# A change to a kernel

A Trainium2 kernel in Tile for eight cores. Each change is traced through the code before it is run; then its result is given, and at the end why.

## The inputs

From the reference program:

~~~python
kernel_name = 'mk_xattn_ffn_d1_seqx_r4_ec5ece'
~~~

The reference program's inputs, by name, type and shape, before any split over the cores:

~~~text
x: bfloat16 [8, 512, 256]
ctx_1024: bfloat16 [8, 1601, 256]
L0_xattn_Wq: bfloat16 [256, 256]
L0_xattn_bq: bfloat16 [256]
L0_xattn_Wk: bfloat16 [256, 256]
L0_xattn_bk: bfloat16 [256]
L0_xattn_Wv: bfloat16 [256, 256]
L0_xattn_bv: bfloat16 [256]
L0_xattn_Wo: bfloat16 [256, 256]
L0_xattn_bo: bfloat16 [256]
L0_ffn_w_gate: bfloat16 [704, 256]
L0_ffn_w_up: bfloat16 [704, 256]
L0_ffn_w_down: bfloat16 [256, 704]
~~~

## The kernel

This version passes the check below.

~~~python
from contextlib import ExitStack
import concourse.bass as bass
from concourse import mybir
from concourse.masks import make_identity
F32 = mybir.dt.float32
BF = mybir.dt.bfloat16
I32 = mybir.dt.int32
ALU = mybir.AluOpType
ACTF = mybir.ActivationFunctionType
AX = mybir.AxisListType
ALL = ("core_a", "core_b", "hbm")
B, S, D, SK, H, HD, FI = 8, 512, 256, 1601, 16, 16, 704
NT = 13
HORD = (0, 2, 4, 6, 1, 3, 5, 7)
GROUPS = [list(range(8))]
BIG = float(2**22)
SHRINK = 1.0 + 2.0**-20
def input_shard_spec():
    return {
        "x": (ALL, None, None),
        "ctx_1024": (ALL, None, None),
        "L0_ffn_w_gate": (ALL, None),
        "L0_ffn_w_up": (ALL, None),
        "L0_ffn_w_down": (ALL, None),
    }
def kernel(tc, ins, outs):
    nc = tc.nc
    with tc.sbuf_pool(name="const", bufs=1) as cp, tc.sbuf_pool(
        name="work", bufs=3
    ) as wp, tc.sbuf_pool(name="single", bufs=1) as lp, tc.sbuf_pool(name="pt", bufs=5) as ptp, tc.psum_pool(
        name="psA", bufs=1
    ) as psA, tc.tile_pool(
        name="dr", bufs=1, space=bass.MemoryType.DRAM
    ) as dp:
        _kernel(tc, nc, ins, outs, cp, lp, wp, ptp, psA, dp)
def _kernel(tc, nc, ins, outs, cp, lp, wp, ptp, psA, dp):
    x_d, ctx_d, out_d = ins["x"], ins["ctx_1024"], outs[0]
    ET = mybir.EngineType
    every = {ET.PE, ET.Activation, ET.DVE, ET.Pool}
    es = ExitStack()
    es.enter_context(tc.manual_schedule(engines=every))
    V, A, G, T = nc.vector, nc.scalar, nc.gpsimd, nc.tensor
    xs = cp.tile([128, 4, D], BF, name="xs")
    xsrc = x_d[0].rearrange("(t p) d -> p t d", p=128)
    wnat = {k: cp.tile([128, 2, D], BF, name="n" + k) for k in ("Wq", "Wk", "Wv", "Wo")}
    cx = cp.tile([128, 12, D], BF, name="cx")
    cxl = cp.tile([65, D], BF, name="cxl")
    csrc = ctx_d[0, 0:1536].rearrange("(p t) d -> p t d", t=12)
    bcol = cp.tile([128, 4, 2], BF, name="bcol")
    bo_b = cp.tile([128, D], BF, name="bo_b")
    wsh = cp.tile([128, 3, 11, 16], BF, name="wsh")
    def wload(eng, k):
        eng.dma_start(out=wnat[k][:], in_=ins["L0_xattn_" + k][:, :].rearrange("(b p) d -> p b d", p=128))
    def bload(i, k):
        nc.sync.dma_start(
            out=bcol[:, i], in_=ins["L0_xattn_" + k][:].rearrange("(b p) -> p b", p=128), allow_slow_non_contiguous=True
        )
    nc.sync.dma_start(out=xs[:, 0:2], in_=xsrc[:, 0:2])
    wload(A, "Wk")
    nc.sync.dma_start(out=cx[:, 0:4], in_=csrc[:, 0:4])
    wload(nc.sync, "Wq")
    bload(0, "bq")
    bload(1, "bk")
    wload(nc.sync, "Wv")
    nc.sync.dma_start(out=cx[:, 4:8], in_=csrc[:, 4:8])
    nc.sync.dma_start(out=cx[:, 8:12], in_=csrc[:, 8:12])
    nc.sync.dma_start(out=cxl[:], in_=ctx_d[0, 1536:1601])
    nc.sync.dma_start(out=xs[:, 2:4], in_=xsrc[:, 2:4])
    for i, k in enumerate(("w_gate", "w_up", "w_down")):
        nc.sync.dma_start(
            out=wsh[:, i], in_=ins["L0_ffn_" + k][:, :].flatten().rearrange("(p n c) -> p n c", p=128, c=16)
        )
    wload(nc.sync, "Wo")
    bload(2, "bv")
    nc.sync.dma_start(out=bo_b[:], in_=ins["L0_xattn_bo"][:].unsqueeze(0).to_broadcast([128, D]))
    warm = cp.tile([128, 1], F32, name="warm")
    mhalf = cp.tile([128, 4], F32, name="mhalf")
    G.memset(mhalf[:], -0.5)
    pows = cp.tile([128, 2], F32, name="pows")
    G.memset(pows[:, 0:1], -0.5)
    G.memset(pows[:, 1:2], 0.5)
    A.activation(out=warm[:], in_=mhalf[:, 0:1], func=ACTF.Exp)
    ident = cp.tile([128, 128], BF, name="ident")
    make_identity(nc, ident[:])
    pi = cp.tile([128, 1], I32, name="pi")
    G.iota(pi[:], pattern=[[0, 1]], base=0, channel_multiplier=1)
    vaug = cp.tile([128, NT, H, HD + 1], BF, name="vaug")
    V.tensor_scalar(out=pi[:], in0=pi[:], scalar1=16, scalar2=4, op0=ALU.bitwise_and, op1=ALU.logical_shift_right)
    msk = cp.tile([128, 2], F32, name="msk")
    V.tensor_copy(out=msk[:, 1:2], in_=pi[:])
    V.tensor_scalar(out=msk[:, 0:1], in0=msk[:, 1:2], scalar1=-1.0, scalar2=1.0, op0=ALU.mult, op1=ALU.add)
    bcf = cp.tile([128, 2, 2], F32, name="bcf")
    bqm = cp.tile([128, 2, 2], F32, name="bqm")
    def rstd(mv, n):
        ve = wp.tile([128, 2], F32, name="ve", tag="ve")
        r = wp.tile([128, 2], F32, name="rs", tag="rs")
        G.tensor_scalar(out=ve[:, :n], in0=mv[:, :n, 1], scalar1=1e-5, scalar2=1.0, op0=ALU.add, op1=ALU.mult)
        G.tensor_tensor(out=r[:, :n], in0=ve[:, :n], in1=mhalf[:, :n], op=ALU.pow)
        return r
    xn = cp.tile([128, 4, D], BF, name="xn")
    def ln1(t0):
        st = wp.tile([128, 2, 6], F32, name="st", tag="st")
        mv = wp.tile([128, 2, 2], F32, name="mv", tag="mv")
        for t in range(2):
            V.bn_stats(out=st[:, t], in_=xs[:, t0 + t])
        for t in range(2):
            V.bn_aggr(out=mv[:, t], in_=st[:, t])
        r1 = rstd(mv, 2)
        yield
        for t in range(2):
            V.tensor_scalar(
                out=xn[:, t0 + t], in0=xs[:, t0 + t], scalar1=mv[:, t, 0:1], scalar2=r1[:, t : t + 1], op0=ALU.subtract, op1=ALU.mult
            )
    def act_copy(out, in_):
        A.activation(out=out, in_=in_, func=ACTF.Copy)
    def dve_copy(out, in_):
        V.tensor_copy(out=out, in_=in_)
    wT = {k: cp.tile([128, 2, D], BF, name="T" + k) for k in wnat}
    xnT = cp.tile([128, 2, S], BF, name="xnT")
    qz = cp.tile([128, 2, 2, S], BF, name="qz")
    cT = cp.tile([128, 2, SK], BF, name="cT")
    kT = cp.tile([128, 2, SK], BF, name="kT")
    mstack = ExitStack()
    mpool = None
    def m_tile(shape, dt, name):
        return mpool.tile(shape, dt, name=name, tag="m")
    def wtrans(k, pt, copy):
        ps = pt([128, 2, 256], BF, "wtp")
        for ki in range(2):
            for ob in range(2):
                T.transpose(out=ps[:, ki, ob * 128 : ob * 128 + 128], in_=wnat[k][:, ob, ki * 128 : ki * 128 + 128], identity=ident[:])
        copy(wT[k][:], ps[:])
    def xtrans(t0, pt, copy):
        ps = pt([128, 2, 256], BF, "xtp")
        for ki in range(2):
            for t in range(2):
                T.transpose(out=ps[:, ki, t * 128 : t * 128 + 128], in_=xn[:, t0 + t, ki * 128 : ki * 128 + 128], identity=ident[:])
        copy(xnT[:, :, t0 * 128 : t0 * 128 + 256], ps[:])
    def qproj(b, q0, pt, split):
        ps = pt([128, 256], F32, "qps")
        for ki in range(2):
            T.matmul(ps[:], lhsT=wT["Wq"][:, ki, b * 128 : b * 128 + 128], rhs=xnT[:, ki, q0 : q0 + 256], start=ki == 0, stop=ki == 1)
        V.tensor_scalar(out=qz[:, b, 0, q0 : q0 + 256], in0=ps[:], scalar1=bcf[:, 0, b : b + 1], scalar2=msk[:, 0:1], op0=ALU.add, op1=ALU.mult)
        if split:
            A.activation(out=qz[:, b, 1, q0 : q0 + 256], in_=ps[:], func=ACTF.Identity, scale=msk[:, 1:2], bias=bqm[:, b, 1:2])
        else:
            V.tensor_scalar(out=qz[:, b, 1, q0 : q0 + 256], in0=ps[:], scalar1=bcf[:, 0, b : b + 1], scalar2=msk[:, 1:2], op0=ALU.add, op1=ALU.mult)
    def ctrans(t0, pt, copies):
        nj, m = (2, 128) if t0 < 12 else (1, 65)
        n = (nj - 1) * 128 + m
        ps = pt([128, 2, 256], BF, "ctp")
        for ki in range(2):
            for j in range(nj):
                src = cx[:, t0 + j] if t0 < 12 else cxl[:]
                T.transpose(out=ps[:, ki, j * 128 : j * 128 + m], in_=src[:, ki * 128 : ki * 128 + 128], identity=ident[:m, :m])
        o = t0 * 128
        if len(copies) == 1:
            copies[0](cT[:, :, o : o + n], ps[:, :, :n])
        else:
            for ki in range(2):
                copies[ki](cT[:, ki, o : o + n], ps[:, ki, :n])
    def kproj(t0, b, pt, act):
        n = 256 if t0 < 12 else 65
        o = t0 * 128
        ps = pt([128, 256], F32, "kps")
        for ki in range(2):
            T.matmul(ps[:, :n], lhsT=wT["Wk"][:, ki, b * 128 : b * 128 + 128], rhs=cT[:, ki, o : o + n], start=ki == 0, stop=ki == 1)
        if act:
            A.activation(out=kT[:, b, o : o + n], in_=ps[:, :n], func=ACTF.Identity, bias=bcf[:, 1, b : b + 1])
        else:
            V.tensor_scalar(out=kT[:, b, o : o + n], in0=ps[:, :n], scalar1=bcf[:, 1, b : b + 1], scalar2=None, op0=ALU.add)
    def vproj(t0, b, pt, copy):
        nj, m = (2, 128) if t0 < 12 else (1, 65)
        ps = pt([128, 2, 8, HD], F32, "vps")
        for j in range(nj):
            kk = (t0 + j) * 128
            for ki in range(2):
                T.matmul(
                    ps[:m, j], lhsT=cT[:, ki, kk : kk + m], rhs=wT["Wv"][:, ki, b * 128 : b * 128 + 128], start=ki == 0 and j == 0, stop=ki == 1, skip_group_check=True
                )
        copy(vaug[:m, t0 : t0 + nj, b * 8 : b * 8 + 8, :HD], ps[:m, :nj])
    with tc.psum_pool(name="psP", bufs=6) as psP:
        def p_tile(shape, dt, name):
            return psP.tile(shape, dt, name=name, tag="p")
        ln = ln1(0)
        next(ln)
        G.memset(vaug[:, :, :, HD : HD + 1], 1.0)
        wtrans("Wk", p_tile, act_copy)
        ctrans(0, p_tile, (act_copy,))
        ctrans(2, p_tile, (dve_copy,))
        wtrans("Wq", p_tile, act_copy)
        for _ in ln:
            pass
        V.tensor_copy(out=bcf[:], in_=bcol[:, 0:2])
        V.tensor_tensor(out=bqm[:], in0=bcf[:, 0].unsqueeze(2).to_broadcast([128, 2, 2]), in1=msk[:].unsqueeze(1).to_broadcast([128, 2, 2]), op=ALU.mult)
        kproj(0, 0, p_tile, True)
        kproj(2, 0, p_tile, True)
        xtrans(0, p_tile, dve_copy)
        qproj(0, 0, p_tile, True)
        wtrans("Wv", p_tile, dve_copy)
    def quant_steps(src, dst, nb, floor, tag, wp=wp):
        P = 128
        am = wp.tile([P, nb], F32, name="am", tag="am" + tag)
        sc = wp.tile([P, nb], F32, name="sc", tag="sc" + tag)
        rs = wp.tile([P, nb], F32, name="rq", tag="rq" + tag)
        t = wp.tile([P, nb, 16], F32, name="qt", tag="qt" + tag)
        M = wp.tile([P, nb, 16], F32, name="qM", tag="qM" + tag)
        V.tensor_reduce(out=am[:], in_=src, axis=AX.X, op=ALU.max, apply_absolute_value=True)
        V.tensor_scalar(out=sc[:], in0=am[:], scalar1=1.0 / 6.0, scalar2=floor, op0=ALU.mult, op1=ALU.max)
        V.tensor_scalar(out=rs[:], in0=sc[:], scalar1=SHRINK, scalar2=None, op0=ALU.mult)
        yield
        V.reciprocal(out=rs[:], in_=rs[:])
        V.tensor_tensor(out=t[:], in0=src, in1=rs[:].unsqueeze(2).to_broadcast([P, nb, 16]), op=ALU.mult)
        yield
        V.tensor_scalar(out=M[:].bitcast(I32), in0=t[:].bitcast(I32), scalar1=0x7FFFFFFF, scalar2=None, op0=ALU.bitwise_and)
        V.tensor_scalar(out=M[:], in0=M[:], scalar1=1.0, scalar2=BIG, op0=ALU.max, op1=ALU.mult)
        G.tensor_tensor(out=t[:], in0=t[:], in1=M[:], op=ALU.add)
        G.tensor_tensor(out=t[:], in0=t[:], in1=M[:], op=ALU.subtract)
        G.tensor_tensor(out=dst, in0=t[:], in1=sc[:].unsqueeze(2).to_broadcast([P, nb, 16]), op=ALU.mult)
    def quant(*args):
        for _ in quant_steps(*args):
            pass
    gT = cp.tile([128, 2, 2, FI], BF, name="gT")
    dT = cp.tile([128, 6, D], BF, name="dT")
    gn = [cp.tile([128, 6, D], BF, name="gn%d" % k) for k in range(2)]
    dn = cp.tile([128, 2, FI], BF, name="dn")
    wq_s = cp.tile([128, 528], BF, name="wq_s")
    def weights_gather():
        wall = cp.tile([128, 8, 528], BF, name="wall")
        with tc.collective(replica_groups=GROUPS, shared_outs=[wall[:]], sems=1) as cc:
            inc = cc.remote_dma_broadcast_einops(wall[:], wq_s[:], remote_sem=cc.sems[0], repeat="R p f -> S p R f")
            cc.wait_inc(cc.sems[0], inc, acquire=[wall[:]])
        wd = dp.tile([3, 8, 128, 176], BF, name="wd")
        for k in range(3):
            nc.sync.dma_start(out=wd[k].rearrange("r p f -> p r f"), in_=wall[:, :, k * 176 : k * 176 + 176])
        wfl = wd[:].rearrange("k r p f -> k (r p f)")
        for k in range(2):
            gsrc = wfl[k].rearrange("(o d) -> o d", d=D)
            nc.sync.dma_start(out=gn[k][:, 0:5], in_=gsrc[0:640].rearrange("(t p) d -> p t d", p=128))
            nc.sync.dma_start(out=gn[k][0:64, 5], in_=gsrc[640:704])
        nc.sync.dma_start(out=dn[:], in_=wfl[2].rearrange("(b p i) -> p b i", b=2, p=128))
    def gtrans(k, ki, hh):
        ps = m_tile([128, 384], BF, "gtp")
        n = 384 if hh == 0 else 320
        for t in range(3):
            m = min(128, n - t * 128)
            T.transpose(out=ps[:, t * 128 : t * 128 + m], in_=gn[k][:m, 3 * hh + t, ki * 128 : ki * 128 + 128], identity=ident[:m, :m])
        V.tensor_copy(out=gT[:, ki, k, 384 * hh : 384 * hh + n], in_=ps[:, :n])
    def dtrans(hh):
        ps = m_tile([128, 2, D], BF, "dtp")
        for j in range(2):
            t = 2 * hh + j
            m = 128 if t < 5 else 64
            for b in range(2):
                T.transpose(out=ps[:m, j, b * 128 : b * 128 + 128], in_=dn[:, b, t * 128 : t * 128 + m], identity=ident[:])
        if hh < 2:
            V.tensor_copy(out=dT[:, 2 * hh : 2 * hh + 2], in_=ps[:])
        else:
            V.tensor_copy(out=dT[:, 4], in_=ps[:, 0])
            V.tensor_copy(out=dT[:64, 5], in_=ps[:64, 1])
    crow = cp.tile([128, D], F32, name="crow_sb")
    xr = cp.tile([128, 4, D], F32, name="xr")
    def const_row():
        ps = m_tile([128, D], F32, "crow")
        for ki in range(2):
            T.matmul(ps[:], lhsT=bcol[:, 2, ki : ki + 1].to_broadcast([128, 128]), rhs=wT["Wo"][:, ki], start=ki == 0, stop=ki == 1)
        V.tensor_tensor(out=crow[:], in0=ps[:], in1=bo_b[:], op=ALU.add)
        for t in range(4):
            G.tensor_tensor(out=xr[:, t], in0=xs[:, t], in1=crow[:], op=ALU.add)
    def rest():
        mt, dc = m_tile, dve_copy
        wqs = quant_steps(wsh[:].rearrange("p k n c -> p (k n) c"), wq_s[:].rearrange("p (n c) -> p n c", c=16), 33, 1e-12, "w", lp)
        ln = ln1(2)
        stages = [
            lambda: vproj(0, 0, mt, dc),
            lambda: vproj(2, 0, mt, dc),
            lambda: ctrans(4, mt, (dc,)),
            lambda: ctrans(6, mt, (dc,)),
            lambda: kproj(4, 0, mt, False),
            lambda: (kproj(6, 0, mt, False), next(wqs)),
            lambda: (vproj(4, 0, mt, dc), next(wqs)),
            lambda: (vproj(6, 0, mt, dc), next(wqs, None)),
            lambda: (ctrans(8, mt, (dc,)), weights_gather()),
            lambda: ctrans(10, mt, (dc,)),
            lambda: kproj(8, 0, mt, False),
            lambda: kproj(10, 0, mt, False),
            lambda: vproj(8, 0, mt, dc),
            lambda: vproj(10, 0, mt, dc),
            lambda: (ctrans(12, mt, (dc,)), next(ln)),
            lambda: kproj(12, 0, mt, False),
            lambda: (vproj(12, 0, mt, dc), next(ln, None)),
            lambda: qproj(1, 0, mt, False),
            lambda: kproj(0, 1, mt, False),
            lambda: kproj(2, 1, mt, False),
            lambda: vproj(0, 1, mt, dc),
            lambda: vproj(2, 1, mt, dc),
            lambda: kproj(4, 1, mt, False),
            lambda: kproj(6, 1, mt, False),
            lambda: vproj(4, 1, mt, dc),
            lambda: vproj(6, 1, mt, dc),
            lambda: kproj(8, 1, mt, False),
            lambda: kproj(10, 1, mt, False),
            lambda: vproj(8, 1, mt, dc),
            lambda: vproj(10, 1, mt, dc),
            lambda: (kproj(12, 1, mt, False), vproj(12, 1, mt, dc)),
            lambda: xtrans(2, mt, dc),
            lambda: qproj(0, 256, mt, False),
            lambda: qproj(1, 256, mt, False),
            lambda: wtrans("Wo", mt, dc),
            lambda: const_row(),
        ]
        stages += [(lambda k=k, ki=ki, hh=hh: gtrans(k, ki, hh)) for k in range(2) for ki in range(2) for hh in range(2)]
        stages += [(lambda hh=hh: dtrans(hh)) for hh in range(3)]
        for f in stages:
            f()
            yield 0
    def gather(qt, y):
        ev = cp.tile([128, 8, D], BF, name="every%d" % qt)
        with tc.collective(replica_groups=GROUPS, shared_outs=[ev[:]], sems=1) as cc:
            inc = cc.remote_dma_broadcast_einops(ev[:], y[:], remote_sem=cc.sems[0], repeat="R p f -> S p R f")
            cc.wait_inc(cc.sems[0], inc, acquire=[ev[:]])
        nc.sync.dma_start(out=out_d[:, qt * 128 : qt * 128 + 128, :].rearrange("r p d -> p r d"), in_=ev[:])
    def ffn(qt, O, lag=5):
        def transp(src, o, n):
            ps = m_tile([128, n, 128], BF, "ftp")
            w = src.shape[1] - 128 * (n - 1)
            for i in range(n):
                m = 128 if i < n - 1 else w
                T.transpose(out=ps[:m, i], in_=src[:, i * 128 : i * 128 + m], identity=ident[:])
            if w == 128:
                V.tensor_copy(out=o, in_=ps[:])
            else:
                V.tensor_copy(out=o[:, : n - 1], in_=ps[:, : n - 1])
                V.tensor_copy(out=o[:w, n - 1], in_=ps[:w, n - 1])
        oT = wp.tile([128, 2, 128], BF, name="oT", tag="oT")
        transp(O, oT[:], 2)
        yield 0
        ps = m_tile([128, D], F32, "aps")
        for ki in range(2):
            T.matmul(ps[:], lhsT=oT[:, ki], rhs=wT["Wo"][:, ki], start=ki == 0, stop=ki == 1)
        x2 = wp.tile([128, D], F32, name="x2", tag="x2")
        V.tensor_tensor(out=x2[:], in0=ps[:], in1=xr[:, qt], op=ALU.add)
        st = wp.tile([128, 6], F32, name="st2", tag="st2")
        mv = wp.tile([128, 1, 2], F32, name="mv2", tag="mv2")
        V.bn_stats(out=st[:], in_=x2[:])
        V.bn_aggr(out=mv[:, 0], in_=st[:])
        r = rstd(mv, 1)
        xm = wp.tile([128, 16, 16], F32, name="xm", tag="xm")
        V.tensor_scalar(out=xm[:].rearrange("p a b -> p (a b)"), in0=x2[:], scalar1=mv[:, 0, 0:1], scalar2=r[:, 0:1], op0=ALU.subtract, op1=ALU.mult)
        xq = wp.tile([128, D], BF, name="xq", tag="xq")
        quant(xm[:], xq[:].rearrange("p (a b) -> p a b", b=16), 16, 1e-12, "x")
        yield 4
        xT = wp.tile([128, 2, 128], BF, name="xT", tag="xT")
        transp(xq, xT[:], 2)
        yield 0
        hq = wp.tile([128, FI], BF, name="hq", tag="hq")
        cw = FI // 4
        for o in (0, 2 * cw):
            g_s = wp.tile([128, 2 * cw], F32, name="g_s", tag="g_s")
            a_s = wp.tile([128, 2 * cw], F32, name="a_s", tag="a_s")
            for c in (0, cw):
                ps = m_tile([128, 2, 256], F32, "gu")
                for k in range(2):
                    for ki in range(2):
                        T.matmul(ps[:, k, :cw], lhsT=xT[:, ki], rhs=gT[:, ki, k, o + c : o + c + cw], start=ki == 0 and k == 0, stop=ki == 1, skip_group_check=True)
                V.tensor_copy(out=g_s[:, c : c + cw], in_=ps[:, 0, :cw])
                V.tensor_tensor(out=a_s[:, c : c + cw], in0=g_s[:, c : c + cw], in1=ps[:, 1, :cw], op=ALU.mult)
                if o == 0 or c == 0:
                    yield 0
            h2 = wp.tile([128, 22, 16], F32, name="h2", tag="h2")
            A.activation(out=g_s[:], in_=g_s[:], func=ACTF.Tanh, scale=0.5)
            V.scalar_tensor_tensor(out=h2[:].rearrange("p a b -> p (a b)"), in0=g_s[:], scalar=1.0, in1=a_s[:], op0=ALU.add, op1=ALU.mult)
            quant(h2[:], hq[:, o : o + 2 * cw].rearrange("p (a b) -> p a b", b=16), 22, 2e-12, "h")
        yield lag
        hT = wp.tile([128, 6, 128], BF, name="hT", tag="hT")
        transp(hq[:, 0:384], hT[:, 0:3], 3)
        yield 0
        transp(hq[:, 384:704], hT[:, 3:6], 3)
        yield 0
        ps = m_tile([128, D], F32, "dps")
        for t in range(6):
            m = 128 if t < 5 else 64
            T.matmul(ps[:], lhsT=hT[:m, t], rhs=dT[:m, t], start=t == 0, stop=t == 5)
            if t == 2 and qt == 2:
                yield 0
        y = wp.tile([128, D], BF, name="y", tag="y")
        V.scalar_tensor_tensor(out=y[:], in0=ps[:], scalar=0.5, in1=x2[:], op0=ALU.mult, op1=ALU.add)
        gather(qt, y)
    def make_groups():
        out = []
        for ci, (q0, n) in enumerate(((0, 256), (256, 128), (384, 128))):
            per = 512 // n
            for b in range(2):
                banks = []
                for c in range(3):
                    for hs in (HORD[:4], HORD[4:]):
                        for t0 in range(4 * c, 4 * c + 4, per):
                            for h in hs:
                                banks.append([(h, t0 + j, j * n) for j in range(per)])
                gs = [(banks[i : i + 3], 128, 512) for i in range(0, len(banks), 3)]
                tl = [[(2 * k, 12, 0), (2 * k + 1, 12, n)] for k in range(4)]
                gs += [(tl[0:2], 65, 2 * n), (tl[2:4], 65, 2 * n)]
                for i, g in enumerate(gs):
                    out.append((ci, q0, n, b, i == 0, i == len(gs) - 1) + g)
        return out
    pools = ExitStack()
    psS = pools.enter_context(tc.psum_pool(name="psS", bufs=2))
    mpool = mstack.enter_context(tc.psum_pool(name="psM", bufs=1))
    groups = make_groups()
    pts = {}
    Os = {}
    acc = None
    def emit_qk(i):
        ci, q0, n, b, first, last, banks, rows, w = groups[i]
        sp = psS.tile([128, 3, 512], F32, name="S", tag="S")
        pt = ptp.tile([128, 3, 512], BF, name="P", tag="P")
        for bi, bank in enumerate(banks):
            for h, t, col in bank:
                r = 32 * (h // 2)
                T.matmul(
                    sp[:rows, bi, col : col + n],
                    lhsT=kT[r : r + 32, b, t * 128 : t * 128 + rows],
                    rhs=qz[r : r + 32, b, h % 2, q0 : q0 + n],
                    start=True,
                    stop=True,
                    tile_position=(r, 0),
                    skip_group_check=True,
                )
        nb = len(banks)
        A.activation(out=pt[:rows, :nb, :w], in_=sp[:rows, :nb, :w], func=ACTF.Exp, scale=0.25)
        pts[i] = pt
    def emit_av(i):
        nonlocal acc
        ci, q0, n, b, first, last, banks, rows, w = groups[i]
        nq = n // 128
        pt = pts.pop(i)
        if first:
            acc = psA.tile([128, nq, 8, HD + 1], F32, name="acc", tag="acc")
        st = first
        for bi, bank in enumerate(banks):
            for h, t, col in bank:
                for q in range(nq):
                    T.matmul(
                        acc[:, q, h],
                        lhsT=pt[:rows, bi, col + q * 128 : col + q * 128 + 128],
                        rhs=vaug[:rows, t, b * 8 + h],
                        start=st,
                        stop=t == 12,
                        skip_group_check=True,
                    )
                    st = False
        if last:
            if b == 0:
                Os[ci] = wp.tile([128, nq, D], BF, name="O", tag="O%d" % ci)
            rec = wp.tile([128, nq, 8], F32, name="rec", tag="rec%d" % nq)
            V.reciprocal(out=rec[:], in_=acc[:, :, :, HD])
            V.tensor_tensor(
                out=Os[ci][:, :, b * 128 : b * 128 + 128].rearrange("p q (h d) -> p q h d", d=HD),
                in0=acc[:, :, :, :HD],
                in1=rec[:].unsqueeze(3).to_broadcast([128, nq, 8, HD]),
                op=ALU.mult,
            )
            return b == 1
        return False
    def ffn_tail(qt, O):
        def bank(tag, shape=(128, 2, 256)):
            return psT.tile(list(shape), F32, name="t" + tag, tag=tag)
        A.activation(out=warm[:], in_=O[:, 128:129], func=ACTF.Silu)
        def transp(src, dst, tag, w):
            ps = bank(tag, (128, 2, 128))
            for i in range(2):
                wi = min(128, w - 128 * i)
                T.matmul(ps[:wi, i], lhsT=src[:, i * 128 : i * 128 + wi], rhs=ident[:], start=i == 0, stop=True, skip_group_check=True)
            return ps
        oT = lp.tile([128, 2, 128], BF, name="oTl")
        ps = transp(O, oT, "a", 256)
        V.tensor_copy(out=oT[:], in_=ps[:])
        ps = bank("b", (128, D))
        for ki in range(2):
            T.matmul(ps[:], lhsT=oT[:, ki], rhs=wT["Wo"][:, ki], start=ki == 0, stop=ki == 1)
        x2 = lp.tile([128, D], F32, name="x2l")
        V.tensor_tensor(out=x2[:], in0=ps[:], in1=xr[:, qt], op=ALU.add)
        st = lp.tile([128, 6], F32, name="stl")
        mv = lp.tile([128, 2], F32, name="mvl")
        V.bn_stats(out=st[:], in_=x2[:])
        V.bn_aggr(out=mv[:], in_=st[:])
        xc = lp.tile([128, 16, 16], F32, name="xc")
        V.tensor_scalar(out=xc[:].rearrange("p a b -> p (a b)"), in0=x2[:], scalar1=mv[:, 0:1], scalar2=None, op0=ALU.subtract)
        ve = lp.tile([128, 1], F32, name="vel")
        r = lp.tile([128, 2], F32, name="rl")
        G.tensor_scalar(out=ve[:], in0=mv[:, 1:2], scalar1=1e-5, scalar2=SHRINK * SHRINK, op0=ALU.add, op1=ALU.mult)
        G.tensor_tensor(out=r[:], in0=ve[:].to_broadcast([128, 2]), in1=pows[:], op=ALU.pow)
        def quant2(src, dst, nb, tag, late, r):
            am = lp.tile([128, nb], F32, name="am" + tag)
            sc = lp.tile([128, nb], F32, name="sc" + tag)
            rs = lp.tile([128, nb], F32, name="rq" + tag)
            t = lp.tile([128, nb, 16], F32, name="qt" + tag)
            M = lp.tile([128, nb, 16], F32, name="qM" + tag)
            full = [128, nb, 16]
            V.tensor_reduce(out=am[:], in_=src, axis=AX.X, op=ALU.max, apply_absolute_value=True)
            if r is None:
                V.tensor_scalar(out=sc[:], in0=am[:], scalar1=-1.0 / 6.0, scalar2=-1e-12, op0=ALU.mult, op1=ALU.min)
                V.tensor_scalar(out=rs[:], in0=sc[:], scalar1=-SHRINK, scalar2=None, op0=ALU.mult)
            else:
                V.tensor_scalar(out=am[:], in0=am[:], scalar1=-SHRINK / 6.0, scalar2=None, op0=ALU.mult)
                V.tensor_scalar(out=sc[:], in0=am[:], scalar1=r[:, 0:1], scalar2=-1e-12, op0=ALU.mult, op1=ALU.min)
                V.tensor_scalar(out=rs[:], in0=sc[:], scalar1=r[:, 1:2], scalar2=-1.0, op0=ALU.mult, op1=ALU.mult)
            V.reciprocal(out=rs[:], in_=rs[:])
            E = V if late else G
            E.tensor_tensor(out=t[:], in0=src, in1=rs[:].unsqueeze(2).to_broadcast(full), op=ALU.mult)
            A.activation(out=M[:], in_=t[:], func=ACTF.Abs, scale=BIG)
            yield
            V.scalar_tensor_tensor(out=t[:], in0=M[:], scalar=BIG, in1=t[:], op0=ALU.max, op1=ALU.add)
            V.scalar_tensor_tensor(out=t[:], in0=M[:], scalar=BIG, in1=t[:], op0=ALU.max, op1=ALU.subtract)
            E.tensor_tensor(out=dst, in0=t[:], in1=sc[:].unsqueeze(2).to_broadcast(full), op=ALU.mult)
        xq = lp.tile([128, D], BF, name="xql")
        for _ in quant2(xc[:], xq[:].rearrange("p (a b) -> p a b", b=16), 16, "xl", True, r):
            pass
        yield
        xT = lp.tile([128, 2, 128], BF, name="xTl")
        ps = transp(xq, xT, "a", 256)
        V.tensor_copy(out=xT[:], in_=ps[:])
        cws = (256, 256, 192)
        hs, hqs = [], []
        for c in range(3):
            o, cw = c * 256, cws[c]
            gu = bank("g%d" % c)
            for k in range(2):
                for ki in range(2):
                    T.matmul(gu[:, k, :cw], lhsT=xT[:, ki], rhs=gT[:, ki, k, o : o + cw], start=ki == 0 and k == 0, stop=ki == 1, skip_group_check=True)
            s = lp.tile([128, cw], F32, name="sl%d" % c)
            A.activation(out=s[:], in_=gu[:, 0, :cw], func=ACTF.Silu)
            h = lp.tile([128, cw // 16, 16], F32, name="hl%d" % c)
            V.tensor_tensor(out=h[:].rearrange("p a b -> p (a b)"), in0=s[:], in1=gu[:, 1, :cw], op=ALU.mult)
            hs.append(h)
            hqs.append(lp.tile([128, cw], BF, name="hql%d" % c))
        yield
        def hidden(c):
            g = quant2(hs[c][:], hqs[c][:].rearrange("p (a b) -> p a b", b=16), cws[c] // 16, "hl%d" % c, c == 2, None)
            next(g)
            return g
        dps = bank("d", (128, D))
        def down(c):
            hT = lp.tile([128, 2, 128], BF, name="hTl%d" % c)
            ps = transp(hqs[c], hT, "bab"[c], cws[c])
            if c < 2:
                act_copy(hT[:], ps[:])
            else:
                act_copy(hT[:, 0], ps[:, 0])
                V.tensor_copy(out=hT[:64, 1], in_=ps[:64, 1])
            for j in range(2):
                m = 128 if c < 2 or j == 0 else 64
                T.matmul(dps[:], lhsT=hT[:m, j], rhs=dT[:m, 2 * c + j], start=c == 0 and j == 0, stop=c == 2 and j == 1)
        g0 = hidden(0)
        g1 = hidden(1)
        for _ in g0:
            pass
        g2 = hidden(2)
        for _ in g1:
            pass
        down(0)
        for _ in g2:
            pass
        down(1)
        down(2)
        y = lp.tile([128, D], BF, name="yl")
        V.tensor_tensor(out=y[:], in0=dps[:], in1=x2[:], op=ALU.add)
        gather(qt, y)
    side = []
    def add_side(prio, gen, at):
        side.append([prio, at, gen])
        side.sort(key=lambda e: e[0])
    def run_side(i):
        for e in side:
            if e[1] <= i:
                try:
                    e[1] = i + 1 + next(e[2])
                    return True
                except StopIteration:
                    side.remove(e)
                    return run_side(i)
        return False
    add_side(1, rest(), -3)
    emit_qk(0)
    emit_qk(1)
    for i in range(-3, 0):
        run_side(i)
    queue = [0, 1]
    for i in range(2, len(groups) + 2):
        if i == 37:
            es.close()
            es.enter_context(tc.manual_schedule(engines={ET.PE, ET.Activation}))
        if i < len(groups):
            emit_qk(i)
            queue.append(i)
        short = i < len(groups) and groups[i][8] < 512
        busy = i < len(groups) - 1 and not (short and groups[i][5])
        if busy:
            run_side(i)
        k = 1 if len(queue) <= 3 else 2
        if queue and groups[queue[0]][4] and queue[0] > 0 and len(queue) == 3 and i < len(groups):
            k = 0
        for _ in range(k):
            if queue:
                j = queue.pop(0)
                if emit_av(j):
                    ci = groups[j][0]
                    if ci == 0:
                        add_side(2, ffn(0, Os[0][:, 0]), i + 1)
                        add_side(3, ffn(1, Os[0][:, 1]), i + 1)
                    elif ci == 1:
                        add_side(0, ffn(2, Os[1][:, 0], 4), i + 1)
        if busy and not short and i > 37 and i % 2:
            run_side(i)
    while queue:
        emit_av(queue.pop(0))
    es.close()
    mstack.close()
    pools.close()
    with ExitStack() as es:
        mpool = es.enter_context(tc.psum_pool(name="psM2", bufs=1))
        psT = es.enter_context(tc.psum_pool(name="psT", bufs=1))
        es.enter_context(tc.manual_schedule(engines={ET.PE, ET.Activation, ET.Pool}))
        for _ in ffn_tail(3, Os[2][:, 0]):
            while side:
                i += 1
                run_side(i)
~~~

## The check

Each version is built for the chip and then run in the instruction-level simulator with its race detector on. The run must end, and the outputs must be finite and agree with the reference within bounds. A version can fail by a data race, a semaphore race, a deadlock, NaN or inf, wrong values, a read of memory that it has not written, or a refusal by the build. The simulator fills memory that was never written with NaN and refuses most reads of bytes that still belong to an earlier tile. Tile gives a tile its slot at its first write; tiles of one tag take their slots in the order in which the code first writes them, while other ready work may be reordered; a deadlock over slots is found when the kernel is built.

## Change 1, to the kernel above

~~~diff
--- before.py
+++ after.py
@@ -1,5 +1,4 @@
 from contextlib import ExitStack
-import concourse.bass as bass
 from concourse import mybir
 from concourse.masks import make_identity
 F32 = mybir.dt.float32
@@ -29,11 +28,9 @@
         name="work", bufs=3
     ) as wp, tc.sbuf_pool(name="single", bufs=1) as lp, tc.sbuf_pool(name="pt", bufs=5) as ptp, tc.psum_pool(
         name="psA", bufs=1
-    ) as psA, tc.tile_pool(
-        name="dr", bufs=1, space=bass.MemoryType.DRAM
-    ) as dp:
-        _kernel(tc, nc, ins, outs, cp, lp, wp, ptp, psA, dp)
-def _kernel(tc, nc, ins, outs, cp, lp, wp, ptp, psA, dp):
+    ) as psA:
+        _kernel(tc, nc, ins, outs, cp, lp, wp, ptp, psA)
+def _kernel(tc, nc, ins, outs, cp, lp, wp, ptp, psA):
     x_d, ctx_d, out_d = ins["x"], ins["ctx_1024"], outs[0]
     ET = mybir.EngineType
     every = {ET.PE, ET.Activation, ET.DVE, ET.Pool}
@@ -48,7 +45,8 @@
     csrc = ctx_d[0, 0:1536].rearrange("(p t) d -> p t d", t=12)
     bcol = cp.tile([128, 4, 2], BF, name="bcol")
     bo_b = cp.tile([128, D], BF, name="bo_b")
-    wsh = cp.tile([128, 3, 11, 16], BF, name="wsh")
+    wsh = cp.tile([88, 54, 16], BF, name="wsh")
+    wshf = wsh[:].rearrange("p n c -> p (n c)")
     def wload(eng, k):
         eng.dma_start(out=wnat[k][:], in_=ins["L0_xattn_" + k][:, :].rearrange("(b p) d -> p b d", p=128))
     def bload(i, k):
@@ -66,10 +64,10 @@
     nc.sync.dma_start(out=cx[:, 8:12], in_=csrc[:, 8:12])
     nc.sync.dma_start(out=cxl[:], in_=ctx_d[0, 1536:1601])
     nc.sync.dma_start(out=xs[:, 2:4], in_=xsrc[:, 2:4])
-    for i, k in enumerate(("w_gate", "w_up", "w_down")):
-        nc.sync.dma_start(
-            out=wsh[:, i], in_=ins["L0_ffn_" + k][:, :].flatten().rearrange("(p n c) -> p n c", p=128, c=16)
-        )
+    for i, k in enumerate(("w_gate", "w_up")):
+        nc.sync.dma_start(out=wshf[:, i * 256 : i * 256 + 256], in_=ins["L0_ffn_" + k][:, :])
+    for i in range(2):
+        nc.sync.dma_start(out=wshf[32 * i : 32 * i + 32, 512:864], in_=ins["L0_ffn_w_down"][:, 352 * i : 352 * i + 352])
     wload(nc.sync, "Wo")
     bload(2, "bv")
     nc.sync.dma_start(out=bo_b[:], in_=ins["L0_xattn_bo"][:].unsqueeze(0).to_broadcast([128, D]))
@@ -77,6 +75,7 @@
     mhalf = cp.tile([128, 4], F32, name="mhalf")
     G.memset(mhalf[:], -0.5)
     pows = cp.tile([128, 2], F32, name="pows")
+    G.memset(wsh[64:88, 32:54], 0.0)
     G.memset(pows[:, 0:1], -0.5)
     G.memset(pows[:, 1:2], 0.5)
     A.activation(out=warm[:], in_=mhalf[:, 0:1], func=ACTF.Exp)
@@ -185,6 +184,8 @@
         ln = ln1(0)
         next(ln)
         G.memset(vaug[:, :, :, HD : HD + 1], 1.0)
+        wtr = cp.tile([128, 544], BF, name="wtr")
+        G.memset(wtr[96:128, 480:544], 0.0)
         wtrans("Wk", p_tile, act_copy)
         ctrans(0, p_tile, (act_copy,))
         ctrans(2, p_tile, (dve_copy,))
@@ -198,8 +199,7 @@
         xtrans(0, p_tile, dve_copy)
         qproj(0, 0, p_tile, True)
         wtrans("Wv", p_tile, dve_copy)
-    def quant_steps(src, dst, nb, floor, tag, wp=wp):
-        P = 128
+    def quant_steps(src, dst, nb, floor, tag, wp=wp, P=128):
         am = wp.tile([P, nb], F32, name="am", tag="am" + tag)
         sc = wp.tile([P, nb], F32, name="sc", tag="sc" + tag)
         rs = wp.tile([P, nb], F32, name="rq", tag="rq" + tag)
@@ -220,44 +220,36 @@
     def quant(*args):
         for _ in quant_steps(*args):
             pass
-    gT = cp.tile([128, 2, 2, FI], BF, name="gT")
-    dT = cp.tile([128, 6, D], BF, name="dT")
-    gn = [cp.tile([128, 6, D], BF, name="gn%d" % k) for k in range(2)]
-    dn = cp.tile([128, 2, FI], BF, name="dn")
-    wq_s = cp.tile([128, 528], BF, name="wq_s")
+    wq_s = cp.tile([88, 54, 16], BF, name="wq_s")
+    wall = cp.tile([128, 8, 544], BF, name="wall")
+    KD = (128, 128, 96)
     def weights_gather():
-        wall = cp.tile([128, 8, 528], BF, name="wall")
+        wqf = wq_s[:].rearrange("p n c -> p (n c)")
+        ps = m_tile([128, 544], BF, "wsp")
+        for j in range(4):
+            T.transpose(out=ps[:, j * 88 : j * 88 + 88], in_=wqf[:88, j * 128 : j * 128 + 128], identity=ident[:88, :88])
+        for j, w in enumerate(KD):
+            T.transpose(out=ps[:w, 352 + j * 64 : 416 + j * 64], in_=wqf[:64, 512 + j * 128 : 512 + j * 128 + w], identity=ident[:64, :64])
+        V.tensor_copy(out=wtr[:, 0:480], in_=ps[:, 0:480])
+        V.tensor_copy(out=wtr[:96, 480:544], in_=ps[:96, 480:544])
         with tc.collective(replica_groups=GROUPS, shared_outs=[wall[:]], sems=1) as cc:
-            inc = cc.remote_dma_broadcast_einops(wall[:], wq_s[:], remote_sem=cc.sems[0], repeat="R p f -> S p R f")
+            inc = cc.remote_dma_broadcast_einops(wall[:], wtr[:], remote_sem=cc.sems[0], repeat="R p f -> S p R f")
             cc.wait_inc(cc.sems[0], inc, acquire=[wall[:]])
-        wd = dp.tile([3, 8, 128, 176], BF, name="wd")
-        for k in range(3):
-            nc.sync.dma_start(out=wd[k].rearrange("r p f -> p r f"), in_=wall[:, :, k * 176 : k * 176 + 176])
-        wfl = wd[:].rearrange("k r p f -> k (r p f)")
+    def gate_up(ps, xT, c):
         for k in range(2):
-            gsrc = wfl[k].rearrange("(o d) -> o d", d=D)
-            nc.sync.dma_start(out=gn[k][:, 0:5], in_=gsrc[0:640].rearrange("(t p) d -> p t d", p=128))
-            nc.sync.dma_start(out=gn[k][0:64, 5], in_=gsrc[640:704])
-        nc.sync.dma_start(out=dn[:], in_=wfl[2].rearrange("(b p i) -> p b i", b=2, p=128))
-    def gtrans(k, ki, hh):
-        ps = m_tile([128, 384], BF, "gtp")
-        n = 384 if hh == 0 else 320
-        for t in range(3):
-            m = min(128, n - t * 128)
-            T.transpose(out=ps[:, t * 128 : t * 128 + m], in_=gn[k][:m, 3 * hh + t, ki * 128 : ki * 128 + 128], identity=ident[:m, :m])
-        V.tensor_copy(out=gT[:, ki, k, 384 * hh : 384 * hh + n], in_=ps[:, :n])
-    def dtrans(hh):
-        ps = m_tile([128, 2, D], BF, "dtp")
-        for j in range(2):
-            t = 2 * hh + j
-            m = 128 if t < 5 else 64
-            for b in range(2):
-                T.transpose(out=ps[:m, j, b * 128 : b * 128 + 128], in_=dn[:, b, t * 128 : t * 128 + m], identity=ident[:])
-        if hh < 2:
-            V.tensor_copy(out=dT[:, 2 * hh : 2 * hh + 2], in_=ps[:])
-        else:
-            V.tensor_copy(out=dT[:, 4], in_=ps[:, 0])
-            V.tensor_copy(out=dT[:64, 5], in_=ps[:64, 1])
+            for ki in range(2):
+                o = (2 * k + ki) * 88
+                T.matmul(
+                    ps[:, k, :176].rearrange("p (r j) -> p r j", j=88), lhsT=xT[:, ki], rhs=wall[:, 2 * c : 2 * c + 2, o : o + 88],
+                    start=ki == 0 and k == 0, stop=ki == 1, skip_group_check=True,
+                )
+    def down_proj(ps, hT, hf):
+        for j, m in enumerate(KD):
+            o = 352 + j * 64 + hf * 32
+            T.matmul(
+                ps.rearrange("p (r j) -> p r j", j=32), lhsT=hT[:m, j], rhs=wall[:m, :, o : o + 32],
+                start=hf == 0 and j == 0, stop=hf == 1 and j == 2, skip_group_check=True,
+            )
     crow = cp.tile([128, D], F32, name="crow_sb")
     xr = cp.tile([128, 4, D], F32, name="xr")
     def const_row():
@@ -269,7 +261,7 @@
             G.tensor_tensor(out=xr[:, t], in0=xs[:, t], in1=crow[:], op=ALU.add)
     def rest():
         mt, dc = m_tile, dve_copy
-        wqs = quant_steps(wsh[:].rearrange("p k n c -> p (k n) c"), wq_s[:].rearrange("p (n c) -> p n c", c=16), 33, 1e-12, "w", lp)
+        wqs = quant_steps(wsh[:], wq_s[:], 54, 1e-12, "w", lp, 88)
         ln = ln1(2)
         stages = [
             lambda: vproj(0, 0, mt, dc),
@@ -280,12 +272,13 @@
             lambda: (kproj(6, 0, mt, False), next(wqs)),
             lambda: (vproj(4, 0, mt, dc), next(wqs)),
             lambda: (vproj(6, 0, mt, dc), next(wqs, None)),
-            lambda: (ctrans(8, mt, (dc,)), weights_gather()),
+            lambda: ctrans(8, mt, (dc,)),
             lambda: ctrans(10, mt, (dc,)),
             lambda: kproj(8, 0, mt, False),
             lambda: kproj(10, 0, mt, False),
             lambda: vproj(8, 0, mt, dc),
             lambda: vproj(10, 0, mt, dc),
+            lambda: weights_gather(),
             lambda: (ctrans(12, mt, (dc,)), next(ln)),
             lambda: kproj(12, 0, mt, False),
             lambda: (vproj(12, 0, mt, dc), next(ln, None)),
@@ -309,8 +302,6 @@
             lambda: wtrans("Wo", mt, dc),
             lambda: const_row(),
         ]
-        stages += [(lambda k=k, ki=ki, hh=hh: gtrans(k, ki, hh)) for k in range(2) for ki in range(2) for hh in range(2)]
-        stages += [(lambda hh=hh: dtrans(hh)) for hh in range(3)]
         for f in stages:
             f()
             yield 0
@@ -355,34 +346,28 @@
         yield 0
         hq = wp.tile([128, FI], BF, name="hq", tag="hq")
         cw = FI // 4
-        for o in (0, 2 * cw):
+        for hf in range(2):
             g_s = wp.tile([128, 2 * cw], F32, name="g_s", tag="g_s")
             a_s = wp.tile([128, 2 * cw], F32, name="a_s", tag="a_s")
-            for c in (0, cw):
+            for j in range(2):
+                c = j * cw
                 ps = m_tile([128, 2, 256], F32, "gu")
-                for k in range(2):
-                    for ki in range(2):
-                        T.matmul(ps[:, k, :cw], lhsT=xT[:, ki], rhs=gT[:, ki, k, o + c : o + c + cw], start=ki == 0 and k == 0, stop=ki == 1, skip_group_check=True)
+                gate_up(ps, xT, 2 * hf + j)
                 V.tensor_copy(out=g_s[:, c : c + cw], in_=ps[:, 0, :cw])
                 V.tensor_tensor(out=a_s[:, c : c + cw], in0=g_s[:, c : c + cw], in1=ps[:, 1, :cw], op=ALU.mult)
-                if o == 0 or c == 0:
-                    yield 0
+                yield 0
             h2 = wp.tile([128, 22, 16], F32, name="h2", tag="h2")
             A.activation(out=g_s[:], in_=g_s[:], func=ACTF.Tanh, scale=0.5)
             V.scalar_tensor_tensor(out=h2[:].rearrange("p a b -> p (a b)"), in0=g_s[:], scalar=1.0, in1=a_s[:], op0=ALU.add, op1=ALU.mult)
-            quant(h2[:], hq[:, o : o + 2 * cw].rearrange("p (a b) -> p a b", b=16), 22, 2e-12, "h")
-        yield lag
-        hT = wp.tile([128, 6, 128], BF, name="hT", tag="hT")
-        transp(hq[:, 0:384], hT[:, 0:3], 3)
-        yield 0
-        transp(hq[:, 384:704], hT[:, 3:6], 3)
-        yield 0
+            quant(h2[:], hq[:, hf * 352 : hf * 352 + 352].rearrange("p (a b) -> p a b", b=16), 22, 2e-12, "h")
+        yield -lag
+        hT = wp.tile([128, 2, 3, 128], BF, name="hT", tag="hT")
+        for hf in range(2):
+            transp(hq[:, hf * 352 : hf * 352 + 352], hT[:, hf], 3)
+            yield 0
         ps = m_tile([128, D], F32, "dps")
-        for t in range(6):
-            m = 128 if t < 5 else 64
-            T.matmul(ps[:], lhsT=hT[:m, t], rhs=dT[:m, t], start=t == 0, stop=t == 5)
-            if t == 2 and qt == 2:
-                yield 0
+        for hf in range(2):
+            down_proj(ps[:], hT[:, hf], hf)
         y = wp.tile([128, D], BF, name="y", tag="y")
         V.scalar_tensor_tensor(out=y[:], in0=ps[:], scalar=0.5, in1=x2[:], op0=ALU.mult, op1=ALU.add)
         gather(qt, y)
@@ -506,63 +491,50 @@
                 V.tensor_scalar(out=sc[:], in0=am[:], scalar1=r[:, 0:1], scalar2=-1e-12, op0=ALU.mult, op1=ALU.min)
                 V.tensor_scalar(out=rs[:], in0=sc[:], scalar1=r[:, 1:2], scalar2=-1.0, op0=ALU.mult, op1=ALU.mult)
             V.reciprocal(out=rs[:], in_=rs[:])
-            E = V if late else G
-            E.tensor_tensor(out=t[:], in0=src, in1=rs[:].unsqueeze(2).to_broadcast(full), op=ALU.mult)
+            (V if late[0] else G).tensor_tensor(out=t[:], in0=src, in1=rs[:].unsqueeze(2).to_broadcast(full), op=ALU.mult)
             A.activation(out=M[:], in_=t[:], func=ACTF.Abs, scale=BIG)
             yield
             V.scalar_tensor_tensor(out=t[:], in0=M[:], scalar=BIG, in1=t[:], op0=ALU.max, op1=ALU.add)
             V.scalar_tensor_tensor(out=t[:], in0=M[:], scalar=BIG, in1=t[:], op0=ALU.max, op1=ALU.subtract)
-            E.tensor_tensor(out=dst, in0=t[:], in1=sc[:].unsqueeze(2).to_broadcast(full), op=ALU.mult)
+            (V if late[1] else G).tensor_tensor(out=dst, in0=t[:], in1=sc[:].unsqueeze(2).to_broadcast(full), op=ALU.mult)
         xq = lp.tile([128, D], BF, name="xql")
-        for _ in quant2(xc[:], xq[:].rearrange("p (a b) -> p a b", b=16), 16, "xl", True, r):
+        for _ in quant2(xc[:], xq[:].rearrange("p (a b) -> p a b", b=16), 16, "xl", (True, True), r):
             pass
         yield
         xT = lp.tile([128, 2, 128], BF, name="xTl")
         ps = transp(xq, xT, "a", 256)
         V.tensor_copy(out=xT[:], in_=ps[:])
-        cws = (256, 256, 192)
         hs, hqs = [], []
-        for c in range(3):
-            o, cw = c * 256, cws[c]
-            gu = bank("g%d" % c)
-            for k in range(2):
-                for ki in range(2):
-                    T.matmul(gu[:, k, :cw], lhsT=xT[:, ki], rhs=gT[:, ki, k, o : o + cw], start=ki == 0 and k == 0, stop=ki == 1, skip_group_check=True)
-            s = lp.tile([128, cw], F32, name="sl%d" % c)
-            A.activation(out=s[:], in_=gu[:, 0, :cw], func=ACTF.Silu)
-            h = lp.tile([128, cw // 16, 16], F32, name="hl%d" % c)
-            V.tensor_tensor(out=h[:].rearrange("p a b -> p (a b)"), in0=s[:], in1=gu[:, 1, :cw], op=ALU.mult)
+        for hf in range(2):
+            h = lp.tile([128, 22, 16], F32, name="hl%d" % hf)
+            hff = h[:].rearrange("p a b -> p (a b)")
+            for j in range(2):
+                gu = bank(("g0", "g1", "g2", "b")[2 * hf + j])
+                gate_up(gu, xT, 2 * hf + j)
+                s = lp.tile([128, 176], F32, name="sl%d%d" % (hf, j))
+                A.activation(out=s[:], in_=gu[:, 0, :176], func=ACTF.Silu)
+                V.tensor_tensor(out=hff[:, 176 * j : 176 * j + 176], in0=s[:], in1=gu[:, 1, :176], op=ALU.mult)
             hs.append(h)
-            hqs.append(lp.tile([128, cw], BF, name="hql%d" % c))
+            hqs.append(lp.tile([128, 352], BF, name="hql%d" % hf))
         yield
-        def hidden(c):
-            g = quant2(hs[c][:], hqs[c][:].rearrange("p (a b) -> p a b", b=16), cws[c] // 16, "hl%d" % c, c == 2, None)
-            next(g)
-            return g
         dps = bank("d", (128, D))
-        def down(c):
-            hT = lp.tile([128, 2, 128], BF, name="hTl%d" % c)
-            ps = transp(hqs[c], hT, "bab"[c], cws[c])
-            if c < 2:
-                act_copy(hT[:], ps[:])
-            else:
-                act_copy(hT[:, 0], ps[:, 0])
-                V.tensor_copy(out=hT[:64, 1], in_=ps[:64, 1])
-            for j in range(2):
-                m = 128 if c < 2 or j == 0 else 64
-                T.matmul(dps[:], lhsT=hT[:m, j], rhs=dT[:m, 2 * c + j], start=c == 0 and j == 0, stop=c == 2 and j == 1)
-        g0 = hidden(0)
-        g1 = hidden(1)
-        for _ in g0:
-            pass
-        g2 = hidden(2)
-        for _ in g1:
-            pass
-        down(0)
-        for _ in g2:
-            pass
-        down(1)
-        down(2)
+        hTs = [lp.tile([128, 3, 128], BF, name="hTl%d" % c) for c in range(2)]
+        def turn(c):
+            ps = bank(("g0", "a")[c], (128, 3, 128))
+            for j, m in enumerate(KD):
+                T.matmul(ps[:m, j], lhsT=hqs[c][:, j * 128 : j * 128 + m], rhs=ident[:], start=j == 0, stop=True, skip_group_check=True)
+            act_copy(hTs[c][:, 0:2], ps[:, 0:2])
+            V.tensor_copy(out=hTs[c][:96, 2], in_=ps[:96, 2])
+        gs = [quant2(hs[c][:], hqs[c][:].rearrange("p (a b) -> p a b", b=16), 22, "hl%d" % c, (True, False) if c == 0 else (True, True), None) for c in range(2)]
+        next(gs[0])
+        next(gs[1])
+        for g in gs:
+            for _ in g:
+                pass
+        for c in range(2):
+            turn(c)
+        for c in range(2):
+            down_proj(dps[:], hTs[c], c)
         y = lp.tile([128, D], BF, name="yl")
         V.tensor_tensor(out=y[:], in0=dps[:], in1=x2[:], op=ALU.add)
         gather(qt, y)
@@ -574,8 +546,10 @@
         for e in side:
             if e[1] <= i:
                 try:
-                    e[1] = i + 1 + next(e[2])
-                    return True
+                    n = next(e[2])
+                    e[1] = i + 1 + max(n, -n - 1)
+                    if n >= 0:
+                        return True
                 except StopIteration:
                     side.remove(e)
                     return run_side(i)
@@ -606,12 +580,10 @@
                 if emit_av(j):
                     ci = groups[j][0]
                     if ci == 0:
-                        add_side(2, ffn(0, Os[0][:, 0]), i + 1)
+                        add_side(0.5, ffn(0, Os[0][:, 0]), i + 1)
                         add_side(3, ffn(1, Os[0][:, 1]), i + 1)
                     elif ci == 1:
                         add_side(0, ffn(2, Os[1][:, 0], 4), i + 1)
-        if busy and not short and i > 37 and i % 2:
-            run_side(i)
     while queue:
         emit_av(queue.pop(0))
     es.close()
@@ -620,8 +592,11 @@
     with ExitStack() as es:
         mpool = es.enter_context(tc.psum_pool(name="psM2", bufs=1))
         psT = es.enter_context(tc.psum_pool(name="psT", bufs=1))
-        es.enter_context(tc.manual_schedule(engines={ET.PE, ET.Activation, ET.Pool}))
-        for _ in ffn_tail(3, Os[2][:, 0]):
-            while side:
-                i += 1
-                run_side(i)
+        es.enter_context(tc.manual_schedule(engines={ET.PE, ET.Activation}))
+        tail = ffn_tail(3, Os[2][:, 0])
+        next(tail)
+        while side:
+            i += 1
+            run_side(i)
+        for _ in tail:
+            pass
~~~

### Trace

1. The hunks in order.
 - The DRAM pool and `bass` import go.
 - `wsh` becomes `[88, 54, 16]`, with new loads and a memset of `wsh[64:88, 32:54]`.
 - `wtr [128, 544]` is added, with a memset of `wtr[96:128, 480:544]`.
 - `quant_steps` gains `P`.
 - `gT`, `dT`, `gn`, `dn` and `wd` go. `wq_s` changes shape and `wall [128, 8, 544]` is read directly.
 - `weights_gather` gains seven transposes in one tag "m" tile.
 - `gate_up` and `down_proj` replace `gtrans`/`dtrans`.
 - In `rest()`, `weights_gather()` leaves the `ctrans(8)` stage and becomes a stage of its own after `vproj(10, 0)`; the eleven last stages go.
 - `ffn` and `ffn_tail` use the new helpers, with psT tags "g0", "a" and "b" reused.
 - `run_side` accepts a negative yield, `ffn(0)` gets priority 0.5, the second `run_side` goes, and the last manual schedule drops Pool.

2. Shard loads. The old view held 128·176 = 22528 elements, which equals 88·256 and 32·704. Gate fills columns 0:256, up 256:512, and the down halves fill partitions 0:32 and 32:64 of columns 512:864. Is anything in `wsh` unwritten? Partitions 64:88 of columns 512:864 are groups 32:54, exactly the memset. Zero blocks give am 0, sc 1e-12, t 0, and BIG minus BIG is 0, so the quantiser stays finite.

3. `weights_gather`. The tile is 544·2 = 1088 bytes, inside one 2 KiB bank. Four transposes write `[128, 88]` at 0, 88, 176 and 264; three write `[w, 64]` at 352, 416 and 480, with w = 128, 128, 96. All runs are even and start on 4-byte boundaries, which the Trainium skill's PSUM page asks for 2-byte transposes to land in place. The copies take 0:480 on 128 partitions and 480:544 on 96; the memset covers the other 32. `wtr` is wholly written before the broadcast.

4. `gate_up`. For c = 0, ranks 0 and 1 supply 88 rows each, columns 0:176; c = 3 gives ranks 6 and 7. Offset `(2k+ki)*88` selects the transposed block just written. Only the k = 0, ki = 0 matmul has start; k = 1 then finds clear bits and overwrites. The indices agree.

5. `down_proj`. Column 352 + 64j + 32hf + i holds down row i, hidden index 352hf + 128j + p. The lhsT rows are the same p, with m = 128, 128, 96. Start occurs once and stop on the sixth matmul. Output column 32r + i is correct.

6. The tail banks: psT has a, b, g0, g1, g2 and d, six banks, plus psM2 and psA, eight in all. Does "b" collide between `bank("b", (128, D))` and the fourth `gu`? The x2 add, its only reader, precedes xT, on which that matmul depends, so it is free by then. "g0" is reused by `turn(0)` after its Silu and product, both of which feed hqs[0].

7. `run_side`. A yield of 0 gives max(0, -1) = 0, as before; -5 gives a delay of 4 and lets the next entry run. Can ffn(0), now ahead of `rest`, read `xr` too early? The stage count decides that, so it is taken next.

8. Stage count. `rest` advances at i = -3, -2, -1 (stages 1 to 3), and then once per i from 2, so stage s is emitted at i = s - 2. The list now has: 1–8 through `vproj(6, 0)`; 9 `ctrans(8)`; 10 `ctrans(10)`; 11, 12 kproj; 13, 14 vproj; 15 `weights_gather()`; 16 `ctrans(12)`; 17 kproj; 18 vproj; 19 `qproj(1, 0)`; 20 `kproj(0, 1)`; 21 `kproj(2, 1)`; and so on to 37 `const_row()`. The last is at i = 35; ffn(0) starts only after group 35's AV, so `xr` is safe.

9. Now the consumers. For ci = 0, n = 256 and per = 2. Banks per b are 3·2·2·4 = 48, giving 16 groups plus 2 tails, 18 in all. Group 18 is therefore the first with b = 1, and its three banks are h = 0, 2, 4 with t = 0, 1. `emit_qk(18)` reads `kT[r : r + 32, 1, 0:256]` and `qz[..., 1, ...]`.

10. Which line writes those bytes before that read? `qproj(1, 0)`, stage 19, is emitted at i = 17, in time. `kproj(0, 1)`, stage 20, is emitted at i = 18. In the loop body `emit_qk(i)` stands before `run_side(i)`, so at i = 18 the QK matmuls are traced first and the writer of `kT[:, 1, 0:256]` follows. In the passing code `weights_gather()` shared stage 9, so `kproj(0, 1)` was stage 19, at i = 17: exactly one trip ahead. The new separate stage consumes that margin.

11. Could another line cover it? The kproj calls before the loop have b = 0 only, no memset touches `kT`, and `busy` is true for all these trips (w is 512) with just one `run_side(i)` call in each, so no extra call catches up. Nor can reordering help: at i = 18 PE is under `manual_schedule`, and a read traced before the only write has no producer to depend on. The later write would wait for the read.

12. Neighbours. Group 19 needs `kproj(2, 1)`, stage 21, now at i = 19 and after `emit_qk(19)`; it is late as well, for h = 0, 2 at t = 2, 3. `kproj(4, 1)` comes at i = 22, and group 23 first needs it, so that one is in time. `vproj(0, 1)` is at i = 20 and `vproj(2, 1)` at 21; AV of 18 is held to i = 21 by the k = 0 rule and follows `run_side`, so it is in time. `kproj(12, 0)` at i = 15 precedes group 16.

13. Forecast: the weight layout, gather and new matmuls hold up. The QK matmul of group 18 reads the b = 1 half of `kT` before anything writes it, on every schedule. The bytes are never-written memory, filled with NaN, and the expected first failure is a read of unwritten memory.

Verdict before the run: it reads memory that it has not written, or goes out of bounds (chance of passing: 4 in 100).

### Result

The version read memory that it had not written, or went out of bounds.

~~~text
concourse.bass_interp.WorkerFailure: Worker process crashed during simulation: 3 (exit code 1), 4 (exit code 1), 5 (exit code 1), 6 (exit code 1), 7 (exit code 1)
Worker 3 raised RuntimeError: Attempt to read data for sbuf tensor kT_169 (id: 33) accessed memory that's uninitialized
(The other workers' errors are in this exception's `raised`, and on stderr.)
~~~

## Trying a fix

Step 10 found it: worker 3's uninitialised `kT_169` is `kT`, read by `emit_qk(18)` before stage 20, `kproj(0, 1)`. Step 12's late `kproj(2, 1)` is the same slip. Sharing a stage between `vproj(10, 0)` and `weights_gather()` moves both one trip earlier.

~~~diff
--- before.py
+++ after.py
@@ -278,6 +278,5 @@
             lambda: kproj(10, 0, mt, False),
             lambda: vproj(8, 0, mt, dc),
-            lambda: vproj(10, 0, mt, dc),
-            lambda: weights_gather(),
+            lambda: (vproj(10, 0, mt, dc), weights_gather()),
             lambda: (ctrans(12, mt, (dc,)), next(ln)),
             lambda: kproj(12, 0, mt, False),
~~~

`kproj(0, 1)` becomes stage 19 at i = 17 and `kproj(2, 1)` stage 20 at i = 18, each one trip before its group. The shared stage takes two tag "m" tiles in sequence, each copied out by Vector, as other stages do. The new layout and tail have not yet run to an output, so a hidden fault there is the remaining risk; recounted indices and eight banks speak against it. Chance of passing: 87 in 100.

The patched version passed the check.

The run confirms the order: with 36 stages both late `kproj` calls are traced a trip before their groups, and the layout and tail pass with them, though no run tested those hunks alone. The patched version was not run on a chip. The patch cures the fault and adds no order beyond it. It gives up only the separate stage; the old place beside `ctrans(8, ...)` would restore the same count.

## Why change 1 failed

The rule comes from the code's order, together with the check's refusal of unwritten reads: Tile orders accesses as they are traced, so a read traced ahead of its only writer has no producer to wait for. Before the change, one trip of margin in the stage count protected these reads. A chip would be harmed: the scores would use whatever bytes lay there, giving wrong values (not run).

The trace in hindsight. The forecast was right. Steps 8 to 10 decided it, and step 12 rightly found the second late read, group 19 against `kproj(2, 1)`; the failing run did not show that one separately. It is absent from the patched version, where that stage runs at i = 18. Recounted, the 37 stages of the failing version, 18 groups per b at ci = 0 and the AV hold to i = 21 stand.

To carry over. When a stage is added to a list that advances one entry per loop trip, recount the trip of every later producer against its first consumer, including which of the two is emitted first inside that trip.
